# A change to a kernel

A Trainium2 kernel in raw Bass. Each change is traced through the code before it is run; then its result is given, and at the end why.

## The inputs

The reference program's inputs, by name, type and shape:

~~~text
L0_attn_hidden_states: float32 [4, 256, 512]
L0_attn_Wqkv: float32 [512, 544]
L0_attn_Wo: float32 [512, 512]
L0_ffn_router_w: float32 [512, 16]
L0_ffn_router_b: float32 [16]
L0_ffn_router_bias: float32 [16]
L0_ffn_ew1: float32 [16, 512, 128]
L0_ffn_eb1: float32 [16, 128]
L0_ffn_ew2: float32 [16, 512, 128]
L0_ffn_eb2: float32 [16, 128]
L0_ffn_ew3: float32 [16, 128, 512]
L0_ffn_eb3: float32 [16, 512]
L0_ffn_sw1: float32 [512, 256]
L0_ffn_sb1: float32 [256]
L0_ffn_sw2: float32 [512, 256]
L0_ffn_sb2: float32 [256]
L0_ffn_sw3: float32 [256, 512]
L0_ffn_sb3: float32 [512]
~~~

## The kernel

This version passes the check below. Parts that the changes do not touch are left out, as marked.

~~~python
from contextlib import ExitStack
import numpy as np
import concourse.bass as bass
from concourse import mybir
from concourse.alu_op_type import AluOpType as ALU
F32 = mybir.dt.float32
BF16 = mybir.dt.bfloat16
I32 = mybir.dt.int32
U32 = mybir.dt.uint32
ACT = mybir.ActivationFunctionType
AX_X = mybir.AxisListType.X
ds = bass.ds
P = 128
BATCH, SEQ, DIM = 4, 256, 512
TOKENS = BATCH * SEQ
NT = TOKENS // P
KC = DIM // P
# ... lines 18 to 26 left out
LEAD = 5
LAST = LEAD
BIASED = 3
DVE_TURNED = (5, 7)
LN_AT = (None, None, 4, 3)
EARLY = 2
JP = 32
HEADS, HD = 32, 16
# ... lines 35 to 46 stand in the diff
EPART = (0, 1, 2, 0, 1, 0)
GROWS = len(GPART) * (E + 1)
C_ID, C_IOTA, C_PIDX, C_ROW, C_PART, C_END = 0, 128, 256, 257, 273, 275
B_UP, B_ONE, B_ID, B_MASK, B_SEL, B_END = 0, 128, 256, 384, 512, 1024
def bf16_parts(a):
    parts, rest = [], a.astype(np.float64)
    for _ in range(3):
        bits = rest.astype(np.float32).view(np.uint32)
# ... lines 55 to 59 left out
def shape_constants():
# ... lines 61 to 74 left out
    for c in range(4):
        const_b[:, B_SEL + c * P:B_SEL + (c + 1) * P] = i[:, None] == (i // 32 * 32 + 2 * c + i % 2)[None, :]
    slopes = (2.0 ** (-2.0 ** (-(np.log2(HEADS) - 3)))) ** np.arange(1, HEADS + 1, dtype=np.float64)
    slopes = slopes.astype(np.float32).astype(np.float64)
    pos = np.arange(SEQ, dtype=np.float64)
    rows_q = np.concatenate([
        np.broadcast_to(bf16_parts(slopes)[:, :, None], (3, HEADS, SEQ)),
        bf16_parts(-slopes[:, None] * pos[None, :])])
    at = np.arange(SEQ)
    steps = [(t, n) for t in range(QT) for n in range(1, STEPS + 1)]
    step_q = np.stack([np.where((at // P == t) & (at % P // STEP < n), NEG, 0.0) for t, n in steps])
    step_k = np.stack([(at // P == t) & (at % P // STEP == n) for t, n in steps])
    rows_q = np.concatenate([rows_q, np.broadcast_to(step_q[:, None, :], (len(steps), HEADS, SEQ))]).astype(np.float32)
    rows_k = np.concatenate([np.tile(pos, (3, 1)), np.ones((3, SEQ)), step_k, np.ones((3, SEQ))])
    rows_k = np.repeat(rows_k[:, None, :], BATCH, 1).astype(np.float32)
    return {"const_f": const_f, "const_b": const_b, "rows_q": np.ascontiguousarray(rows_q), "rows_k": rows_k}
def build(nc, x_in, wqkv_in, wo_in, rw_in, rb_in, rbias_in, ew1, eb1, ew2, eb2, ew3, eb3,
          sw1, sb1, sw2, sb2, sw3, sb3, const_f, const_b, rows_q, rows_k, out):
    with ExitStack() as ctx:
        def sb(name, shape, dt=F32):
            return ctx.enter_context(nc.sbuf_tensor(name, shape, dt))
        sems = {}
        def sem(name):
            if name not in sems:
                sems[name] = ctx.enter_context(nc.semaphore(name))
# ... lines 100 to 107 stand in the diff
        w3 = sb("w3", [P, E, DIM])
        turns = sb("turns", [P, KC * (DIM + 2 * HD)])
        sw12 = turns[:, 0:KC * 2 * SHARED].rearrange("p (c f) -> p c f", c=KC)
        wkv = turns[:, KC * 2 * SHARED:].rearrange("p (c f) -> p c f", c=KC)
        turns2 = sb("turns2", [P, KC * DIM])
        sw3s = turns2[:, 0:SHARED // P * DIM].rearrange("p (c d) -> p c d", d=DIM)
        wo = turns2[:].rearrange("p (c d) -> p c d", d=DIM)
        xg_first = turns2[:, SHARED // P * DIM:].rearrange("p (c d) -> p c d", d=DIM)
        rw = sb("rw", [P, KC, 2 * E])
        cf = sb("cf", [P, C_END])
        cb = sb("cb", [P, B_END], BF16)
# ... lines 119 to 122 left out
        e3x = sb("e3x", [GROWS, DIM], BF16)
# ... lines 124 to 131 left out
        ident = cf[:, C_ID:C_ID + P]
        iota = cf[:, C_IOTA:C_IOTA + P]
        upper = cb[:, B_UP:B_UP + P]
        ones = cb[:, B_ONE:B_ONE + P]
        identb = cb[:, B_ID:B_ID + P]
        mask = cb[:, None, B_MASK:B_MASK + P].to_broadcast([P, 2, P])
# ... lines 138 to 140 left out
        def view(kind, shape, dt=F32, at=None):
            n = int(np.prod(shape[1:]))
            words = n if dt != BF16 else (n + 1) // 2
            if at is None:
                at = used[kind]
                used[kind] += words
                assert used[kind] <= WORDS, (kind, used[kind])
            v = arena[0:shape[0], at:at + words]
# ... lines 149 to 155 left out
        xn = view("ffn", [P, NT, DIM])
        yg = view("ffn", [P, NT, CHOICES, DIM], at=0)
# ... lines 158 to 169 left out
        xg = view("ffn", [P, 2, DIM])
        xgT = view("ffn", [P, 2, KC, P])
        onehot_p = view("ffn", [P, CHOICES * NT, P], BF16, at=xg_at)
        onehot_j = view("ffn", [P, CHOICES * NT, 2, JP], BF16, at=xg_at + CHOICES * NT * P // 2)
        jcmp = view("ffn", [E, JP, E], at=xg_at + CHOICES * NT * P // 2 + CHOICES * NT * JP)
        ysb = view("ffn", [P, 3, DIM])
# ... lines 176 to 207 left out
        qside = view("att", [P, 2, HEADS, SEQ], BF16)
        kT = view("att", [P, BATCH, SEQ], BF16)
        kp_at = used["att"]
        kp = view("att", [HD, 3, SEQ], BF16)
        odd = view("att", [P, SEQ])
        m3 = view("att", [P, 2, 3, HEADS // 2])
        mr = view("att", [HEADS, P])
        mp = view("att", [HEADS, 3, P], BF16)
        vv = view("att", [P, BATCH, QT, 2 * HD + 2])
        sums = (view("att", [P, SEQ], at=kp_at), view("att", [P, SEQ], at=used["att"]))
        kvT = view("att", [2 * HD, SEQ])
        used["att"] = max(used["att"], early)
        aT = [view("att", [P, KC, SEQ]) for _ in range(2)]
        xa = [a.rearrange("p c t -> p (c t)").rearrange("p (t d) -> p t d", t=QT) for a in aT[::-1]]
        xaT0 = view("att", [P, KC, SEQ])
        rest_of = xaT0[:, 0]
        inverse = xaT0[:, 1:3].rearrange("p c t -> p (c t)")[:, 0:3 * SEQ // 2].bitcast(BF16).rearrange("p (k t) -> p k t", k=3)
        pr_at = used["att"]
        pr = view("att", [P, 2, 2, 3 * 2 * P])
        xaT = (xaT0, view("att", [P, KC, SEQ], at=pr_at))
        rb = view("att", [P, 2, SEQ], at=pr_at + KC * SEQ)
        qp = view("att", [P, 3, KC, SEQ], BF16, at=pr_at + 2 * 3 * 2 * P)
        def pr_blocks(par, pair):
            return pr[:, par, pair, :].rearrange("p (n h q) -> p n h q", n=3, h=2)
        ps = ctx.enter_context(nc.psum_tensor("ps", [P, 8, 512], F32))
# ... lines 233 to 237 left out
        PS_ST, PS_S, PS_O, PS_A = 0, 4, 6, 7
        def z_bank(t):
            return PS_HT if t == 7 else PS_Y + t % 2
        def bc(ap, shape):
            return ap.to_broadcast(shape)
        e3f = xgT[0:GROWS, 0].rearrange("p c q -> p (c q)")
        e3t = xgT[0:GROWS, 1].rearrange("p c q -> p (c q)")
# ... lines 245 to 251 stand in the diff
            at = sum(c for counts in FIRST_COUNTS[:i] for c in counts)
            half = at + FIRST_COUNTS[i][0]
# ... lines 254 to 270 stand in the diff
                nc.sync.dma_start(xn_dram[t * P:(t + 1) * P, :], xn[:, t, :]).then_inc(sem("xn_out"), 16)
            if f == 1:
                nc.sync.wait_ge(sem("a_wo"), NT)
                nc.sync.dma_start(sw3s, sw3.rearrange("(c p) d -> p c d", p=P)).then_inc(sem("wo_in"), 16)
            if f == 0:
                for e in range(0, E, EG):
                    for part in range(2):
# ... lines 278 to 280 left out
            if f == 0:
                nc.sync.dma_start(wkv, wqkv_in[:, DIM:].rearrange("(c p) n -> p c n", p=P)).then_inc(sem("wqkv_in"), 16)
# ... lines 283 to 292 left out
            if f == 0:
                nc.sync.dma_start(wq, wqkv_in[:, 0:DIM].rearrange("(c p) n -> p c n", p=P)).then_inc(sem("wqkv_in"), 16)
# ... lines 295 to 299 left out
                nc.sync.wait_ge(sem("s_z"), NT)
                for g in range(2):
                    nc.sync.dma_start(wo[g::2], wo_in.rearrange("(c g p) n -> g p c n", g=2, p=P // 2)[g]).then_inc(sem("wo_in"), 16)
        def att_sp():
            sp = nc.sync
            def outs(b, items=range(len(ITEMS))):
                for n in items:
# ... lines 307 to 328 stand in the diff
                heads = slice(half * HEADS // 2, (half + 1) * HEADS // 2)
                rows = [slice(q * HEADS // 2, (q + 1) * HEADS // 2) for q in range(QT)]
                sp.wait_ge(sem("m_parts"), 2 * b + half + 1)
                sp.dma_start(m_dram[p, :, half].rearrange("k r q -> r k q"), mp[:]).then_inc(sem("m_out"), 16)
                sp.wait_ge(sem("m_out"), 16 * (2 * b + half + 1))
                for q in range(QT):
                    sp.dma_start(qside[R_MAX:ROWS, p, heads, q * P:(q + 1) * P], m_dram[p, :, half, rows[q], :]).then_inc(sem(f"m_in{half}"), 16)
            outs(0, (0, 1, 2, 3))
            sp.wait_ge(sem("comb"), NT // 2)
            q_rows(0, 0, HEADS // 2)
            outs(0, (4,))
            outs(1, (0, 1))
            q_rows(0, HEADS // 2, HEADS)
            outs(1, (2, 3, 4))
            sp.wait_ge(sem("comb"), NT)
            q_rows(1, 0, HEADS)
# ... lines 345 to 348 left out
            def sums_of_even(p):
                b, c = p // KC, p % KC
                last = b + 1 == BATCH
                sp.wait_ge(sem("oT"), 2 * p + 1)
                if last and c == 1:
                    sp.wait_ge(sem("inverse"), b)
                if last and c >= 2:
                    sp.wait_ge(sem("normed"), 2 * b + c - 1)
                into, rows = (sums[(c + 1) % 2], slice(0, P, 2)) if last else (sums[b % 2], slice(2 * c, P, 32) if c else slice(0, P, 2))
                sp.dma_start(into[rows], aT[b % 2][rows.start + 1::rows.step, c]).then_inc(sem(f"even_sums{p % 2}"), 16)
            def odd_in(p):
                b, c = p // KC, p % KC
                last = b + 1 == BATCH
                sp.wait_ge(sem("oT"), 2 * p + 2)
                into, rows = (sums[(c + 1) % 2], slice(0, P, 2)) if last else (sums[b % 2], slice(2 * c, P, 32) if c else slice(0, P, 2))
                sp.dma_start(into[rows.start + 1::rows.step], odd[rows]).then_inc(sem(f"odd_in{p % 2}"), 16)
                sp.wait_ge(sem(f"even_sums{p % 2}"), 16 * (p // 2 + 1))
                sp.dma_start(aT[b % 2][1::2, c], odd[1::2]).then_inc(sem(f"odd_in{p % 2}"), 16)
            for b in range(BATCH):
                sums_of_even(4 * b)
                odd_in(4 * b)
                sums_of_even(4 * b + 1)
                if b + 2 < BATCH:
                    q_rows(b + 2, 0, HEADS // 2)
                odd_in(4 * b + 1)
                if b + 1 < BATCH:
                    m_rows(b + 1, 0)
# ... lines 376 to 384 stand in the diff
        def _(sp):
            for n in range(0, NT, 2):
                sp.dma_start(x[:, n:n + 2, :], x_in[n * P:(n + 2) * P, :].rearrange("(t p) d -> p t d", p=P)).then_inc(sem(f"x_in{n // 2}"), 16)
            sp.wait_ge(sem("pool_set"), 1)
            sp.dma_start(rw[:, :, 0:E], rw_in.rearrange("(c p) e -> p c e", p=P)).then_inc(sem("small_in"), 16)
            sp.dma_start(rbc[:, 0, :], rb_in.partition_broadcast(P)).then_inc(sem("small_in"), 16)
            sp.dma_start(rbc[:, 1, :], rbias_in.partition_broadcast(P)).then_inc(sem("small_in"), 16)
            sp.dma_start(shb[:, 0, :], sb1.rearrange("(c p) -> p c", p=P), allow_slow_non_contiguous=True).then_inc(sem("shb_in"), 16)
            sp.dma_start(shb[:, 1, :], sb2.rearrange("(c p) -> p c", p=P), allow_slow_non_contiguous=True).then_inc(sem("shb_in"), 16)
            for n in range(len(EPART)):
                sp.dma_start(e3f[n * E:(n + 1) * E, :], eb3).then_inc(sem("e3_in"), 16)
            sp.dma_start(e3f[len(EPART) * E:, :], sb3.partition_broadcast(len(EPART))).then_inc(sem("e3_in"), 16)
            sp.dma_start(eb[:, 0:INTER], eb1).then_inc(sem("bias_in"), 16)
            sp.dma_start(eb[:, INTER:], eb2).then_inc(sem("bias_in"), 16)
            experts_in(sp, 0, 1)
# ... lines 400 to 402 left out
            for t in range(NT):
                sp.wait_ge(sem("comb"), NT + t + 1)
                sp.dma_start(out[t * P:(t + 1) * P, :], x[:, t, :]).then_inc(sem("stored"), 16)
            sp.wait_ge(sem("stored"), 16 * NT)
        def bias_parts():
# ... lines 408 to 415 left out
            for n in range(2):
                link(pool.tensor_copy(e3x[:], e3f))
                link(pool.tensor_scalar(e3t, e3x[:], cf[0:GROWS, C_PART + n:C_PART + n + 1], None, ALU.mult))
                link(pool.tensor_tensor(e3f, e3f, e3t, ALU.subtract))
            link(pool.tensor_copy(e3x[:], e3f))
        def gate_parts(f):
# ... lines 422 to 427 left out
            def part(n, count=1):
                return gparts[:, :, n * E:(n + count) * E].rearrange("p t (n e) -> p t n e", e=E)
# ... lines 430 to 436 left out
        def ln_rstd(f, n):
            nc.gpsimd.wait_ge(sem("var"), 2 * f + n + 1)
            at = slice(LN[f][n][0], LN[f][n][-1] + 1)
            nc.gpsimd.tensor_tensor(rstd[:, at], varE[:, at], neghalf[:, at], ALU.pow).then_inc(sem("rstd"), 1)
        def ffn_pool(f):
# ... lines 442 to 473 left out
            last = [pool.to_reg(2 * rest + k + 1) for k in range(LAST)]
            for k, done in enumerate(last):
# ... lines 476 to 485 left out
        def att_pool():
            pool = nc.gpsimd
            def parts(b, n):
                c, i = ITEMS[n], len(ITEMS) * b + n
                r, low = (rb[:, i % 2], qp[:, :, c, :]) if c is not None else (rb[0:HD, i % 2], kp)
# ... lines 491 to 499 left out
            def maxima_parts(b, half):
                n = 2 * b + half
                pool.wait_ge(sem("m_copy"), n + 1)
                if n >= 1:
                    pool.wait_ge(sem("m_out"), 16 * n)
                link(pool.tensor_copy(mp[:, 0, :], mr[:]))
                link(pool.tensor_tensor(mr[:], mr[:], mp[:, 0, :], ALU.subtract))
                link(pool.tensor_copy(mp[:, 1, :], mr[:]))
                pool.tensor_tensor(mp[:, 2, :], mr[:], mp[:, 1, :], ALU.subtract).then_inc(sem("m_parts"), 1)
# ... lines 509 to 511 left out
            pool.dma_start(qside[R_REST:R_MAX, 0], rows_q).then_inc(sem("rows_in"), 16)
            pool.dma_start(kT[R_REST:ROWS], rows_k).then_inc(sem("rows_in"), 16)
# ... lines 514 to 524 left out
            pool.dma_start(qside[R_REST:R_MAX, 1], rows_q).then_inc(sem("rows1_in"), 16)
# ... lines 526 to 530 left out
            def later_zero(n):
                for pair in range(2):
                    pool.wait_ge(sem("exp"), 2 * n + pair + 1)
                    diagonal = pr_blocks(n % 2, pair)[:, 0:3:2]
                    pool.affine_select(diagonal, diagonal, [[0, 2], [0, 2], [1, P]], ALU.is_ge, 0.0,
                                       base=0, channel_multiplier=-1).then_inc(sem("sel"), 1)
            def inverse_rest(b):
                pool.wait_ge(sem("inv_high"), b + 1)
                link(pool.tensor_tensor(rest_of, sums[b % 2], inverse[:, 0], ALU.subtract))
                link(pool.tensor_copy(inverse[:, 1], rest_of))
            def inverse_low():
                pool.tensor_tensor(inverse[:, 2], rest_of, inverse[:, 1], ALU.subtract).then_inc(sem("inverse"), 1)
            for b in range(BATCH):
                more = b + 1 < BATCH
                for q in range(HEADS // 4):
# ... lines 546 to 548 left out
                    if q == 4 and more:
                        maxima_parts(b + 1, 0)
                    if q == 2 and b >= 1 and more:
                        inverse_rest(b - 1)
                    if q == 3 and b >= 1 and more:
# ... lines 554 to 559 left out
        def _(pool):
            pool.memset(rw[:], 0.0).then_inc(sem("pool_set"), 1)
            pool.dma_start(cb[:], const_b).then_inc(sem("cb_in"), 16)
# ... lines 563 to 569 left out
        def xn_bank(f, t):
            return (PS_XT if f == 0 else PS_S) + t % 2
# ... lines 572 to 576 left out
        def ffn_act(f):
# ... lines 578 to 594 left out
            def shared(first, last):
                for t in range(first, last):
# ... lines 597 to 607 left out
            first = [expert(j) for j in range(3)]
# ... lines 609 to 622 left out
            def weights_copy(j, par, e):
                if not (type(j) is int and j < 2):
                    act.wait_ge(sem(f"gu{f}"), j - 1)
                act.copy(wj[:, par].rearrange("p c f -> p (c f)"), w12[:, ds(e, 1)].rearrange("p a c f -> p (a c f)")).then_inc(sem(f"wj{f}"), 1)
            weights_copy(0, 0, first[0])
            weights_copy(1, 1, first[1])
# ... lines 629 to 635 left out
            weights_copy(2, 0, first[2])
# ... lines 637 to 654 left out
        def att_act():
            act = nc.scalar
            def xa_copy(b, tiles):
                if b >= 2:
                    act.wait_ge(sem("a_q"), KC * (b - 1))
                    act.wait_ge(sem("a_k"), b - 1)
                for t in tiles:
                    act.wait_ge(sem("a_xt"), QT * b + t + 1)
                    act.copy(xaT[b % 2][:, :, t * P:(t + 1) * P],
                             ps[:, xa_bank(b, t), :].rearrange("p (c q) -> p c q", c=KC)).then_inc(sem("a_xaT"), 1)
            def item(b, n):
                c = ITEMS[n]
# ... lines 667 to 673 stand in the diff
                else:
                    act.wait_ge(sem("a_q"), KC * b + c + 1)
                    if b >= 1:
                        act.wait_ge(sem(f"q_out{c}"), 16 * b)
                    act.copy(qp[:, 0, c, :], ps[:, PS_ST + c, 0:SEQ]).then_inc(sem("q1"), 1)
            def outputs(n):
                p = n // 2
                b, c = p // KC, p % KC
                act.wait_ge(sem("pv"), n + 1)
                if n % 2 == 0:
                    if b >= 2 and c == 0:
                        act.wait_ge(sem("a_wo"), QT * (b - 1))
                    act.copy(aT[b % 2][:, c, :], ps[:, PS_O, 0:SEQ]).then_inc(sem("oT"), 1)
                else:
                    if p >= 1:
                        act.wait_ge(sem(f"odd_in{(p - 1) % 2}"), 32 * ((p - 1) // 2 + 1))
                    act.copy(odd[:], ps[:, PS_O, 0:SEQ]).then_inc(sem("oT"), 1)
            def maxima_copy(b, half):
                n = 2 * b + half
# ... lines 693 to 699 stand in the diff
                    act.wait_ge(sem("inverted"), 2 * b)
                act.copy(inverse[:, 0], sums[b % 2]).then_inc(sem("inv_high"), 1)
            def exps(n):
                if n == 0:
                    act.wait_ge(sem("a_q"), KC * BATCH)
                    act.wait_ge(sem("a_k"), BATCH)
                    act.wait_ge(sem("parts"), len(ITEMS) * BATCH)
                if n == 1:
                    for c in range(KC):
                        act.wait_ge(sem(f"q_out{c}"), 16 * BATCH)
                if n >= 2:
                    act.wait_ge(sem("pv"), n - 1)
                for pair in range(2):
                    act.wait_ge(sem("st_done"), 2 * n + pair + 1)
                    bank = PS_ST + 2 * pair
# ... lines 715 to 726 left out
            for b in range(BATCH):
                for q in range(HEADS // 4):
# ... lines 729 to 764 left out
        def ln_stats(f, n):
# ... lines 766 to 775 left out
            at = slice(tiles[0], tiles[-1] + 1)
            dve.tensor_scalar(varE[:, at], mv[:, at, 1], EPS, None, ALU.add).then_inc(sem("var"), 1)
        def ln_rows(f, t):
            dve = nc.vector
            dve.wait_ge(sem("rstd"), 2 * f + 1 + [t in tiles for tiles in LN[f]].index(True))
            dve.tensor_scalar(xn[:, t, :], x[:, t, :], mv[:, t, 0:1], rstd[:, t:t + 1],
                              ALU.subtract, ALU.mult).then_inc(sem("xn"), 1)
        def ffn_dve(f):
            dve = nc.vector
            count = [0]
            chain = sem(f"chain{f}")
            def link(ins):
                count[0] += 1
                ins.then_inc(chain, 1)
                dve.wait_ge(chain, count[0])
            def shared_h(t):
# ... lines 792 to 796 left out
                dve.scalar_tensor_tensor(out=hidden[t // 2 % 2][:, t % 2, :], in0=ps[:, PS_GU + t % 2, SHARED:],
                                         scalar=shb[:, 1, t % 2:t % 2 + 1], in1=sg[:, t % 2, :],
                                         op0=ALU.add, op1=ALU.mult).then_inc(sem("s_h"), 1)
# ... lines 800 to 829 left out
            def scores():
# ... lines 831 to 833 left out
                link(dve.tensor_tensor(t16[:], t16[:], bc(red[:, :, None], [P, NT, E]), ALU.mult))
                link(dve.tensor_tensor(sc[:], t16[:], bc(rbc[:, 1:2, :], [P, NT, E]), ALU.add))
            def groups(between):
# ... lines 837 to 850 left out
                link(dve.tensor_scalar(keep[:], keep[:], -NEG, NEG, ALU.mult, ALU.add))
# ... lines 852 to 854 left out
            def experts():
# ... lines 856 to 862 left out
                dve.tensor_scalar(hv[:], etop[:, :, 0:CHOICES], 0.5, None, ALU.mult)
# ... lines 864 to 871 left out
            def weights_needed():
                link(dve.tensor_tensor(later[:], iota[0:1, EG:E:EG], bc(jexf[0:1, 4:5], [1, E // EG - 1]), ALU.is_le))
                dve.tensor_scalar(need[:], later[:], 48.0, 1.0, ALU.mult, ALU.add).then_inc(sem("need"), 1)
            def slots(between):
# ... lines 876 to 911 left out
                link(dve.tensor_scalar(onehot_j[:, :, 0, :], onehot_j[:, :, 1, :], cf[:, C_PIDX:C_PIDX + 1], None, ALU.mult))
                dve.tensor_tensor(onehot_j[:, :, 1, :], onehot_j[:, :, 1, :], bc(cf[:, C_ROW:C_ROW + n, None], [P, n, JP]),
                                  ALU.mult).then_inc(sem("onehot"), 1)
# ... lines 915 to 921 left out
            def shared_x(t):
                dve.wait_ge(sem("s_z"), NT * f + t + 1)
                dve.scalar_tensor_tensor(out=x[:, t, :], in0=ps[:, z_bank(t), :], scalar=0.5, in1=x[:, t, :],
                                         op0=ALU.mult, op1=ALU.add).then_inc(sem("s_x"), 1)
            def pairs_x(t):
# ... lines 927 to 931 left out
                link(dve.scalar_tensor_tensor(out=x[:, t, :], in0=yg[:, t, 0, :], scalar=hv[:, t, 0:1], in1=x[:, t, :],
                                              op0=ALU.mult, op1=ALU.add))
                dve.scalar_tensor_tensor(out=x[:, t, :], in0=yg[:, t, 1, :], scalar=hv[:, t, 1:2], in1=x[:, t, :],
                                         op0=ALU.mult, op1=ALU.add).then_inc(sem("comb"), 1)
            def biases_x(t):
                dve.wait_ge(sem("c"), BIASED * f + t + 1)
                dve.wait_ge(sem("s_x"), NT * f + t + 1)
                dve.scalar_tensor_tensor(out=x[:, t, :], in0=ps[:, PS_XT + t % 2, :], scalar=0.5, in1=x[:, t, :],
                                         op0=ALU.mult, op1=ALU.add).then_inc(sem("biased"), 1)
# ... lines 941 to 967 left out
            def gated(j, par):
                dve.wait_ge(sem(f"silu{f}"), j + 1)
                dve.scalar_tensor_tensor(out=hj[:, par, :], in0=ps[:, PS_GU + par, P:2 * P], scalar=ebj[:, 1, ds(j, 1)], in1=sg[:, par, 0:P],
                                         op0=ALU.add, op1=ALU.mult).then_inc(sem(f"h{f}"), 1)
            def rows_out(j, par, first=False):
                dve.wait_ge(sem(f"y{f}"), j + 1)
                if not first:
# ... lines 975 to 987 left out
            rows_out(0, 0, first=True)
            gated(2, 0)
            rows_out(1, 1, first=True)
# ... lines 991 to 1027 left out
        def att_norm(b):
            dve = nc.vector
            dve.wait_ge(sem("a_rstd"), b + 1)
            if b >= 2:
                dve.wait_ge(sem("a_xt"), QT * (b - 1))
            for q in range(QT):
                t = QT * b + q
                dve.tensor_scalar(xa[b % 2][:, q, :], x[:, t, :], mv[:, t, 0:1], rstd[:, t:t + 1],
                                  ALU.subtract, ALU.mult).then_inc(sem("a_xn"), 1)
        def att_dve(pairs_x, shared_h, shared_x):
            dve = nc.vector
            link = link_a
            def rest(b, n):
# ... lines 1041 to 1043 left out
                if c is None:
                    dve.wait_ge(sem("kvT"), b + 1)
                    dve.scalar_tensor_tensor(out=rb[0:HD, i % 2], in0=kvT[0:HD, :], scalar=HD ** -0.5, in1=kp[:, 0, :],
                                             op0=ALU.mult, op1=ALU.subtract).then_inc(sem("rest"), 1)
                else:
                    dve.wait_ge(sem("q1"), KC * b + c + 1)
                    dve.tensor_tensor(rb[:, i % 2], ps[:, PS_ST + c, 0:SEQ], qp[:, 0, c, :], ALU.subtract).then_inc(sem("rest"), 1)
            def values(b):
                dve.wait_ge(sem("a_v"), b + 1)
                dve.tensor_copy(vv[:, b, :, 1:2 * HD:2], ps[:, PS_A, SEQ:SEQ + QT * 2 * HD].rearrange("p (t d) -> p t d", t=QT)[:, :, HD:]).then_inc(sem("v_in"), 1)
            def maxima(b, h, bank):
                if b >= 1 and h % (HEADS // 2) == 0:
                    dve.wait_ge(sem("m_t"), 2 * (b - 1) + h // (HEADS // 2) + 1)
                dve.wait_ge(sem("s_done"), HEADS * b + h + 1)
                dve.tensor_reduce(m3[:, h // (HEADS // 2), :, h % (HEADS // 2)], ps[:, bank, 0:3 * P].rearrange("p (n k) -> p n k", n=3),
                                  AX_X, ALU.max).then_inc(sem("s_max"), 1)
            def maxima_joined(b, half):
                dve.wait_ge(sem("s_max"), HEADS * b + (half + 1) * HEADS // 2)
                dve.tensor_tensor(m3[:, half, 1], m3[:, half, 1], m3[:, half, 2], ALU.max).then_inc(sem("m_nm"), 1)
            def invert(b):
                for par in range(2):
                    dve.wait_ge(sem(f"even_sums{par}"), 32 * (b + 1))
                    dve.wait_ge(sem(f"odd_in{par}"), 64 * (b + 1))
                link(dve.reciprocal(sums[b % 2], sums[b % 2]))
                split(b)
            def invert_half(b, half):
                if half == 0:
                    for par in range(2):
                        dve.wait_ge(sem(f"even_sums{par}"), 32 * (b + 1))
                        dve.wait_ge(sem(f"odd_in{par}"), 64 * (b + 1))
                at = sums[b % 2][:, half * P:(half + 1) * P]
                dve.reciprocal(at, at).then_inc(sem("a_inv"), 1)
            def split(b):
                link(dve.tensor_copy(inverse[:, 0], sums[b % 2]))
                link(dve.tensor_tensor(rest_of, sums[b % 2], inverse[:, 0], ALU.subtract))
                link(dve.tensor_copy(inverse[:, 1], rest_of))
# ... lines 1080 to 1087 stand in the diff
                dve.wait_ge(sem(f"odd_in{p % 2}"), 32 * (p // 2 + 1))
                s = sums[(c + 1) % 2]
                dve.reciprocal(s, s).then_inc(sem("a_rec"), 1)
                dve.wait_ge(sem("a_rec"), c + 1)
                dve.tensor_tensor(aT[b % 2][:, c, :], aT[b % 2][:, c, :], s, ALU.mult).then_inc(sem("normed"), 1)
            def residual(b, t):
                dve.wait_ge(sem("a_wo"), QT * b + t + 1)
                at = QT * b + t
                dve.tensor_tensor(x[:, at, :], ps[:, at_bank(b, t), :], x[:, at, :], ALU.add).then_inc(sem("att_x"), 1)
            def row_stats(t):
                dve.wait_ge(sem("att_x"), t + 1)
# ... lines 1099 to 1131 left out
            for b in (2, 3):
                for n in range(len(ITEMS)):
                    early_heads, late_heads = first_heads(b, n)
                    for h in early_heads:
                        maxima(0, h, PS_S + 1 + h % 2)
                    maxima(0, late_heads[0], PS_S + 1 + late_heads[0] % 2)
                    rest(b, n)
                    for h in late_heads[1:]:
                        maxima(0, h, PS_S + 1 + h % 2)
# ... lines 1141 to 1144 left out
            for b in range(BATCH):
                more = b + 1 < BATCH
                for q in range(HEADS // 4):
# ... lines 1148 to 1150 left out
                    if q == 4 and more:
                        maxima_joined(b + 1, 0)
                    if more:
                        maxima(b + 1, 4 * q, PS_S)
                        maxima(b + 1, 4 * q + 1, PS_S + 1)
                    if q == 2 and b >= 1:
                        if more:
# ... lines 1158 to 1160 left out
                    if q == 7 and b >= 1 and more:
                        residual(b - 1, 0)
                    if q == 4 and not more:
                        normalise(b - 1, 1)
                    if q in (5, 7) and not more:
                        normalise_last(q // 2 - 2)
                    if q == 6 and not more:
# ... lines 1168 to 1170 left out
                    if more:
                        maxima(b + 1, 4 * q + 2, PS_S)
                        maxima(b + 1, 4 * q + 3, PS_S + 1)
                    if q == 1 and b >= 1 and more:
                        invert_half(b - 1, 0)
                    if q == 3 and not more:
                        normalise(b - 1, 0)
                    if q == 4 and b >= 1 and more:
                        normalise(b - 1, 0)
                    if q == 5 and b >= 1 and more:
                        normalise(b - 1, 1)
                    if q == 7 and b >= 1:
                        row_stats(QT * (b - 1))
                    if q == (3 if more else 1) and b >= 2:
                        row_stats(QT * (b - 2) + 1)
                        ln_stats(1, b - 2)
                    if b + 1 == BATCH and q in (3, 4, 5, 6):
                        if q == 3:
                            dve.wait_ge(sem("st_done"), HEADS // 2 * b)
                        ln_rows(1, q - 3)
                    if b + 1 == BATCH and q == 7:
                        residual(b - 1, 1)
                        row_stats(QT * (b - 1) + 1)
# ... lines 1194 to 1198 left out
            for t in range(QT):
                residual(BATCH - 1, t)
            for t in range(QT):
                row_stats(QT * (BATCH - 1) + t)
# ... lines 1203 to 1206 left out
        def xn_turn(f, t):
# ... lines 1208 to 1211 left out
            for c in range(KC):
                ins = pe.transpose(ps[:, xn_bank(f, t), c * P:(c + 1) * P], xn[:, t, c * P:(c + 1) * P], ident)
            ins.then_inc(sem("xt"), 1)
        def shared_up(f, t, parts=(0, 1)):
            pe = nc.tensor
            pair, half = t // 2, t % 2
            if t >= 2:
                pe.wait_ge(sem("s_h"), NT * f + t - 1)
            for part in parts:
                cols = slice(part * SHARED + half * P, part * SHARED + half * P + P)
                o = ps[:, PS_GU + half, part * SHARED:(part + 1) * SHARED].rearrange("p (t q) -> p t q", t=2)
# ... lines 1223 to 1226 left out
        def ffn_pe(f):
# ... lines 1228 to 1244 left out
            def logits():
                pe.wait_ge(sem("lgT"), f + 1)
                for t in range(2):
                    ins = pe.transpose(ps[:, PS_MISC, t * P:(t + 1) * P], lgT[:, t * P:(t + 1) * P], ident)
# ... lines 1249 to 1323 left out
            def turn(j, par, n):
                first = type(j) is int and j in (2, 3)
                pe.wait_ge(sem(f"xg{f}_{j if first else par}"), n)
                rows = xg_first if first else xg
                for c in range(KC):
                    ins = pe.transpose(ps[:, PS_XT + par, c * P:(c + 1) * P], rows[:, par, c * P:(c + 1) * P], ident)
# ... lines 1330 to 1332 left out
            def up(j, par, before=None):
                pe.wait_ge(sem(f"xgT{f}"), j + 1)
                pe.wait_ge(sem(f"wj{f}"), j + 1)
                if before is not None:
# ... lines 1337 to 1342 left out
            def down(j, par, e, before=None):
                pe.wait_ge(sem(f"h{f}"), j + 1)
                if before is not None:
# ... lines 1346 to 1348 left out
            turn(0, 0, 16)
            turn(1, 1, 16)
            pe.wait_ge(sem("s_h"), NT * f + FIRST)
            up(0, 0)
            turn(2, 0, 16)
# ... lines 1354 to 1356 left out
            turn(3, 1, 16)
            up(2, 0, 1)
            down(1, 1, expert(1))
            turn(4, 0, 32)
            up(3, 1, 2)
            down(2, 0, expert(2), 1)
            with pe.Fori(0, rest) as i:
                e3 = expert(2 * i + 3)
                turn(2 * i + 5, 1, 16 * i + 32)
# ... lines 1366 to 1368 left out
                turn(2 * i + 6, 0, 16 * i + 48)
# ... lines 1370 to 1382 left out
        def att_pe(shared_down):
            pe = nc.tensor
            pe.wait_ge(sem("s_x"), NT - 2)
            def xa_turn(b, t):
                pe.wait_ge(sem("a_xn"), QT * b + t + 1)
                if b >= 1:
                    pe.wait_ge(sem("a_xaT"), QT * b + t if b >= 2 else QT)
                for c in range(KC):
                    ins = pe.transpose(ps[:, xa_bank(b, t), c * P:(c + 1) * P], xa[b % 2][:, t, c * P:(c + 1) * P], ident)
                ins.then_inc(sem("a_xt"), 1)
            def q_product(b, c, chunks=range(KC)):
                if 0 in chunks:
                    pe.wait_ge(sem("a_xaT"), QT * (b + 1))
# ... lines 1396 to 1399 left out
                for k in chunks:
                    ins = pe.matmul(ps[:, PS_ST + c, 0:SEQ], wq[:, k, c * P:(c + 1) * P], xaT[b % 2][:, k, :], start=(k == 0), stop=(k == KC - 1))
                if KC - 1 in chunks:
                    ins.then_inc(sem("a_q"), 1)
            def kv_product(b, chunks=range(KC)):
                if 0 in chunks and b >= 1:
                    pe.wait_ge(sem("v_in"), b)
                for k in chunks:
                    ins = pe.matmul(ps[0:2 * HD, PS_A, 0:SEQ], wkv[:, k, :], xaT[b % 2][:, k, :], start=(k == 0), stop=(k == KC - 1))
                if KC - 1 in chunks:
                    ins.then_inc(sem("a_k"), 1)
            def v_turn(b):
                pe.wait_ge(sem("kvT"), b + 1)
                for q in range(QT):
                    ins = pe.transpose(ps[:, PS_A, SEQ + q * 2 * HD:SEQ + (q + 1) * 2 * HD], kvT[:, q * P:(q + 1) * P], cf[0:2 * HD, C_ID:C_ID + 2 * HD])
                ins.then_inc(sem("a_v"), 1)
            def scores(b, h, bank):
                p = b % 2
                n = HEADS * b + h
                if n >= 2:
                    pe.wait_ge(sem("s_max"), HEADS if b == 1 and h < 2 else n - 1)
                if h % (HEADS // 2) == 0:
                    half = h // (HEADS // 2)
                    if (b, half) != (1, 1):
                        pe.wait_ge(sem(f"q_in{p}{half}"), Q_INS[half] * (b // 2 + 1 if half == 0 or p == 0 else 1))
                o = ps[:, bank, :]
                pe.matmul(o.rearrange("p (n k) -> p n k", k=P)[:, 0:3:2, :], identb, mask, start=True, stop=True)
                pe.matmul(o[:, 0:P], qside[0:R_MAX, p, h, 0:P], kT[0:R_MAX, b, 0:P], start=False, stop=True, skip_group_check=True)
                pe.matmul(o[:, P:3 * P], qside[0:R_MAX, p, h, P:2 * P], kT[0:R_MAX, b, :], start=False, stop=True,
                          skip_group_check=True).then_inc(sem("s_done"), 1)
            def scores_t(b, g):
                n = 16 * b + g
                if n >= 2:
                    pe.wait_ge(sem("exp"), n - 1)
                if g % 8 == 0:
                    pe.wait_ge(sem(f"m_in{g // 8}"), 32 * (b + 1))
                p = b % 2
                bank = PS_ST + 2 * (g % 2)
                pe.matmul(ps[:, bank, :].rearrange("p (t h q) -> p h t q", t=QT, h=2), kT[0:ROWS, b, 0:P],
                          qside[0:ROWS, p, 2 * g:2 * g + 2, :].rearrange("r h (t q) -> r h t q", t=QT), start=True, stop=True)
                pe.matmul(ps[:, bank + 1, 0:2 * P], kT[0:ROWS, b, P:2 * P], qside[0:ROWS, p, 2 * g:2 * g + 2, P:2 * P],
                          start=True, stop=True).then_inc(sem("st_done"), 1)
            def weigh(n):
                b = n // 8
                pe.wait_ge(sem("sel"), 2 * n + 2)
                if n >= 1:
                    pe.wait_ge(sem("oT"), n)
                for k in range(QT):
                    for h in range(4):
                        o = ps[32 * h:32 * h + 32, PS_O, k * P:SEQ].rearrange("p (t q) -> p t q", q=P)
                        ins = pe.matmul(o, vv[:, b, k, 1 - n % 2:1 - n % 2 + 2 * HD], pr_blocks(n % 2, h // 2)[:, k * QT:(k + 1) * QT - k, h % 2, :],
# ... lines 1451 to 1466 stand in the diff
                pe.wait_ge(sem("normed"), 2 * b + 2 if b + 1 < BATCH else 2 * b + c + 1)
                ins = pe.matmul(ps[:, at_bank(b, t), :], aT[b % 2][:, c, t * P:(t + 1) * P], wo[:, c, :], start=(c == 0), stop=(c == KC - 1))
                if c == KC - 1:
                    ins.then_inc(sem("a_wo"), 1)
            def first_scores(heads):
                for h in heads:
                    if h == 0:
                        pe.wait_ge(sem("a_xaT"), QT * 2)
                        pe.wait_ge(sem("rows_in"), 32)
                    scores(0, h, PS_S + 1 + h % 2)
            for t in range(QT):
# ... lines 1478 to 1480 left out
            for b in range(BATCH):
                for n, c in enumerate(ITEMS):
                    product = (lambda chunks: kv_product(b, chunks)) if c is None else (lambda chunks: q_product(b, c, chunks))
# ... lines 1484 to 1491 left out
                    if (b, n) == (3, 1):
                        max_turn(0, 0)
# ... lines 1494 to 1501 left out
            pe.wait_ge(sem("v_in"), BATCH)
            pe.wait_ge(sem("rest"), len(ITEMS) * BATCH)
            for b in range(BATCH):
                more = b + 1 < BATCH
                for q in range(HEADS // 4):
                    n = 8 * b + q
                    if (b, q) == (0, 0):
# ... lines 1509 to 1516 stand in the diff
                    if more:
                        scores(b + 1, 4 * q + 1, PS_S + 1)
                    if q in (3, 4) and not more:
                        inverse_rows(b - 1, q - 3)
                    if q in (4, 5) and b >= 1 and more:
                        inverse_rows(b - 1, q - 4)
                    if q == 6 and b >= 1 and more:
                        out_part(b - 1, 0, 0)
                        out_part(b - 1, 0, 1)
                    if more:
                        scores(b + 1, 4 * q + 2, PS_S)
                    scores_t(b, 2 * q + 1)
                    if more:
                        scores(b + 1, 4 * q + 3, PS_S + 1)
                    if n == 1:
                        pe.wait_ge(sem("s_max"), HEADS)
# ... lines 1533 to 1546 stand in the diff
                            out_part(b - 1, 0, 2)
                            out_part(b - 1, 0, 3)
                        if q == 7:
                            pe.wait_ge(sem("att_x"), QT * (b - 1) + 1)
                            for c in range(KC):
                                out_part(b - 1, 1, c)
# ... lines 1553 to 1563 stand in the diff
            xn_turn(1, 0)
            weigh(last)
            for t in range(1, 4):
                xn_turn(1, t)
            pe.wait_ge(sem("oT"), last + 1)
            out_part(BATCH - 1, 0, 1)
            for c in range(KC - 2):
                out_part(BATCH - 1, 1, c)
            for t in range(QT):
# ... lines 1573 to 1575 left out
            for t in range(QT):
# ... lines 1577 to 1588 left out
def kernel(**inputs):
# ... lines 1590 to 1597 left out
    for name, a in named.items():
        if name == 'L0_attn_hidden_states':
            a = a.reshape(TOKENS, DIM)
        arrays[f"in_{name}_dram"] = a
        args.append(nc.dram_tensor(f"in_{name}_dram", a.shape, _mybir.dt.from_np(a.dtype), kind="ExternalInput").ap())
    args.append(nc.dram_tensor("out_0_dram", (TOKENS, DIM), _mybir.dt.float32, kind="ExternalOutput").ap())
    build(nc, *args)
    r = _run(nc, [arrays], core_ids=[0])
    return r.results[0]["out_0_dram"].reshape(BATCH, SEQ, DIM)
~~~

## The check

Each version is built for the chip and then run in the instruction-level simulator with its race detector on. The run must end, and the outputs must be finite and agree with the reference within bounds. A version can fail by a data race, a semaphore race, a deadlock, NaN or inf, wrong values, a read of memory that it has not written, or a refusal by the build. The simulator fills memory that was never written with NaN and refuses most reads of bytes that still belong to an earlier tile.

## Change 1, to the kernel above

~~~diff
--- before.py
+++ after.py
@@ -35,12 +35,10 @@
 QT = SEQ // P
 NEG = -1e30
 EPS = 1e-5
-QPART = (0, 0, 0, 1, 1, 2)
-KPART = (0, 1, 2, 0, 1, 0)
+QPART = (0, 0, 1)
 STEP = 16
 STEPS = P // STEP - 1
-SPREAD = len(QPART)
-R_REST = SPREAD * HD
+R_REST = 2 * 3 * HD
 R_MAX = R_REST + 6 + QT * STEPS
 ROWS = R_MAX + 3
 GPART = (0, 0, 0, 1, 1, 2)
@@ -100,8 +98,8 @@
             return sems[name]
         xn_dram = nc.dram_tensor("xn_dram", (TOKENS, DIM), F32).ap()
         y_dram = nc.dram_tensor("y_dram", (ROWS_Y, DIM), F32).ap()
-        q_dram = nc.dram_tensor("q_dram", (BATCH, 3, DIM, SEQ), BF16).ap()
-        k_dram = nc.dram_tensor("k_dram", (BATCH, HD, len(KPART), SEQ), BF16).ap()
+        q_dram = nc.dram_tensor("q_dram", (BATCH, HEADS, HD, 3, SEQ), BF16).ap()
+        k_dram = nc.dram_tensor("k_dram", (BATCH, 2, HD, 3, SEQ), BF16).ap()
         m_dram = nc.dram_tensor("m_dram", (2, 3, 2, HEADS, P), BF16).ap()
         x = sb("x", [P, NT, DIM])
         w12 = sb("w12", [P, E, KC, 2 * INTER])
@@ -245,7 +243,7 @@
         block = ctx.enter_context(nc.Block())
         LN = ((range(0, NT // 2), range(NT // 2, NT)), tuple(range(QT * b, QT * (b + 1)) for b in range(BATCH)))
         ITEMS = (0, 1, None, 2, 3)
-        K_RUNS = ((0, 3), (3, 2), (5, 1))
+        K_STORES = 3
         FIRST_COUNTS = ((1, 2),) * 8 + ((2, 2),) * 2
         def first_heads(b, n):
             i = len(ITEMS) * (b - 2) + n
@@ -254,17 +252,17 @@
             return range(at, half), range(half, half + FIRST_COUNTS[i][1])
         def xa_bank(b, t):
             return PS_S + t if b < 2 else PS_S
-        def m_bank(b, half):
-            return PS_S if (b, half) == (0, 0) else PS_A
+        ps_turned = ps[0:HEADS, PS_S, 3 * P:4 * P]
+        ps_inverse = (ps[:, PS_A, :].rearrange("p (c t) -> p c t", c=2), ps[:, PS_ST + 1:PS_ST + 4:2, SEQ:2 * SEQ])
         def at_bank(b, t):
             return PS_S + 1 - t if b + 2 == BATCH else PS_O if b + 1 == BATCH and t == 1 else PS_A
-        Q_INS = (16 * (len(QPART) + 1), 16 * len(QPART))
+        Q_INS = (16 * (2 + len(QPART)), 16 * (1 + len(QPART)))
         def experts_in(eng, e, part):
             w = (ew1, ew2)[part]
             eng.dma_start(w12[:, e:e + EG, :, part * INTER:(part + 1) * INTER].rearrange("p e c f -> p (e c) f"),
                           w[e:e + EG].rearrange("e (c p) f -> p (e c) f", p=P)).then_inc(sem(f"ew_in{e // EG}"), 16)
         def k_rows(eng, b):
-            eng.dma_start(kT[0:R_REST, b], k_dram[b].rearrange("d r t -> (d r) t")).then_inc(sem(f"q_in{b % 2}0"), 16)
+            eng.dma_start(kT[0:R_REST, b], k_dram[b].rearrange("g d r t -> (g d r) t")).then_inc(sem(f"q_in{b % 2}0"), 16)
         def ffn_sp(f):
             for t in range(NT):
                 nc.sync.wait_ge(sem("xn"), NT * f + t + 1)
@@ -307,22 +305,25 @@
                     c = ITEMS[n]
                     sp.wait_ge(sem("parts"), len(ITEMS) * b + n + 1)
                     if c is None:
-                        for at, count in K_RUNS:
-                            sp.dma_start(k_dram[b, :, at:at + count], kp[:, 0:count]).then_inc(sem("k_out"), 16)
+                        sp.dma_start(k_dram[b, 0], kp[:, 0:1].to_broadcast([HD, 3, SEQ])).then_inc(sem("k_out"), 16)
+                        sp.dma_start(k_dram[b, 1, :, 0:2], kp[:, 1:3]).then_inc(sem("k_out"), 16)
+                        sp.dma_start(k_dram[b, 1, :, 2], kp[:, 1]).then_inc(sem("k_out"), 16)
                     else:
-                        sp.dma_start(q_dram[b, :, c * P:(c + 1) * P, :].rearrange("k p t -> p k t"), qp[:, :, c, :]).then_inc(sem(f"q_out{c}"), 16)
+                        sp.dma_start(q_dram[b, c * 8:(c + 1) * 8].rearrange("h d k t -> (h d) k t"), qp[:, :, c, :]).then_inc(sem(f"q_out{c}"), 16)
             def q_rows(b, first, last):
                 p = b % 2
                 for c in range(first // 8, last // 8):
                     sp.wait_ge(sem(f"q_out{c}"), 16 * (b + 1))
                 if b >= 2:
                     sp.wait_ge(sem("st_done"), HEADS // 2 * (b - 2) + last // 2)
-                for r in range(len(QPART)):
-                    sp.dma_start(qside[r:R_REST:SPREAD, p, first:last],
-                                 q_dram[b, QPART[r], first * HD:last * HD].rearrange("(h d) t -> d h t", d=HD)
+                sp.dma_start(qside[0:3 * HD, p, first:last], q_dram[b, first:last].rearrange("h d k t -> (d k) h t")
+                             ).then_inc(sem(f"q_in{p}{0 if first == 0 else 1}"), 16)
+                for r in range(3):
+                    sp.dma_start(qside[3 * HD + r:R_REST:3, p, first:last],
+                                 q_dram[b, first:last, :, QPART[r]].rearrange("h d t -> d h t")
                                  ).then_inc(sem(f"q_in{p}{0 if first == 0 else 1}"), 16)
                 if first == 0:
-                    sp.wait_ge(sem("k_out"), 16 * len(K_RUNS) * (b + 1))
+                    sp.wait_ge(sem("k_out"), 16 * K_STORES * (b + 1))
                     k_rows(sp, b)
             def m_rows(b, half):
                 p = b % 2
@@ -376,9 +377,9 @@
                 sums_of_even(4 * b + 2)
                 odd_in(4 * b + 2)
                 sums_of_even(4 * b + 3)
-                odd_in(4 * b + 3)
                 if b + 2 < BATCH:
                     q_rows(b + 2, HEADS // 2, HEADS)
+                odd_in(4 * b + 3)
                 if b + 1 < BATCH:
                     m_rows(b + 1, 1)
         @block.sync
@@ -667,7 +668,7 @@
                 if c is None:
                     act.wait_ge(sem("a_k"), b + 1)
                     if b >= 1:
-                        act.wait_ge(sem("k_out"), 16 * len(K_RUNS) * b)
+                        act.wait_ge(sem("k_out"), 16 * K_STORES * b)
                         act.wait_ge(sem("a_v"), b)
                     act.mul(kp[:, 0, :], ps[0:HD, PS_A, 0:SEQ], HD ** -0.5)
                     act.copy(kvT[:], ps[0:2 * HD, PS_A, 0:SEQ]).then_inc(sem("kvT"), 1)
@@ -693,7 +694,7 @@
                 act.wait_ge(sem("m_t"), n + 1)
                 if n >= 1:
                     act.wait_ge(sem("m_parts"), n)
-                act.mul(mr[:], ps[0:HEADS, m_bank(b, half), 0:P], -1.0).then_inc(sem("m_copy"), 1)
+                act.mul(mr[:], ps_turned, -1.0).then_inc(sem("m_copy"), 1)
             def inverse_high(b):
                 act.wait_ge(sem("a_inv"), 2 * (b + 1))
                 if b >= 1:
@@ -1080,8 +1081,8 @@
                 dve.tensor_tensor(inverse[:, 2], rest_of, inverse[:, 1], ALU.subtract).then_inc(sem("inverse"), 1)
             def normalise(b, half):
                 dve.wait_ge(sem("inverted"), 2 * b + half + 1)
-                two = aT[b % 2][:, 2 * half:2 * half + 2].rearrange("p c t -> p (c t)")
-                dve.tensor_tensor(two, ps[:, PS_A, :], two, ALU.mult).then_inc(sem("normed"), 1)
+                two = aT[b % 2][:, 2 * half:2 * half + 2]
+                dve.tensor_tensor(two, ps_inverse[half], two, ALU.mult).then_inc(sem("normed"), 1)
             def normalise_last(c):
                 p, b = KC * (BATCH - 1) + c, BATCH - 1
                 dve.wait_ge(sem(f"even_sums{p % 2}"), 16 * (p // 2 + 1))
@@ -1451,16 +1452,19 @@
                                         start=(k == 0), stop=True, skip_group_check=True)
                 ins.then_inc(sem("pv"), 1)
             def max_turn(b, half):
-                pe.wait_ge(sem("m_nm"), 2 * b + half + 1)
-                pe.transpose(ps[0:HEADS, m_bank(b, half), 0:P], m3[:, half, 0:QT].rearrange("p t h -> p (t h)"), ident).then_inc(sem("m_t"), 1)
+                n = 2 * b + half
+                pe.wait_ge(sem("m_nm"), n + 1)
+                if n >= 1:
+                    pe.wait_ge(sem("m_copy"), n)
+                pe.transpose(ps_turned, m3[:, half, 0:QT].rearrange("p t h -> p (t h)"), ident).then_inc(sem("m_t"), 1)
             def inverse_rows(b, half):
                 pe.wait_ge(sem("inverse"), b + 1)
-                pe.wait_ge(sem("m_copy"), min(2 * b + 4 + half, 2 * BATCH))
-                if half == 1:
-                    pe.wait_ge(sem("normed"), 2 * b + 1)
+                if b >= 1:
+                    pe.wait_ge(sem("att_x"), QT * b)
+                    pe.wait_ge(sem("normed"), 2 * b)
                 for c in (2 * half, 2 * half + 1):
                     for k in range(3):
-                        ins = pe.matmul(ps[:, PS_A, c % 2 * SEQ:(c % 2 + 1) * SEQ], cb[:, B_SEL + c * P:B_SEL + (c + 1) * P], inverse[:, k],
+                        ins = pe.matmul(ps_inverse[half][:, c % 2], cb[:, B_SEL + c * P:B_SEL + (c + 1) * P], inverse[:, k],
                                         start=(k == 0), stop=(k == 2))
                 ins.then_inc(sem("inverted"), 1)
             def out_part(b, t, c):
@@ -1509,8 +1513,6 @@
                         pe.wait_ge(sem("rows1_in"), 16)
                     if (b, q) == (1, 1):
                         pe.wait_ge(sem("wo_in"), 32)
-                    if (b, q) == (0, 0):
-                        pe.wait_ge(sem("m_copy"), 1)
                     if more:
                         scores(b + 1, 4 * q, PS_S)
                     scores_t(b, 2 * q)
@@ -1533,14 +1535,8 @@
                     if n >= 1:
                         weigh(n - 1)
                     if q == 0:
-                        if b >= 2:
-                            pe.wait_ge(sem("att_x"), QT * (b - 1))
                         max_turn(b, 1)
                     if q == 4 and more:
-                        if b == 0:
-                            pe.wait_ge(sem("m_copy"), 2)
-                        else:
-                            pe.wait_ge(sem("normed"), 2 * b - 1)
                         max_turn(b + 1, 0)
                     if b >= 1 and more:
                         if q == 6:
@@ -1553,11 +1549,11 @@
                     if not more:
                         if q == 5:
                             pe.wait_ge(sem("s_max"), HEADS * BATCH)
+                            pe.wait_ge(sem("m_copy"), 2 * BATCH)
                         if q in (5, 6):
                             for c in range(KC):
                                 out_part(b - 1, q - 5, c)
                         if q == 7:
-                            pe.wait_ge(sem("m_copy"), 2 * b + 2)
                             out_part(b, 0, 0)
             last = 8 * BATCH - 1
             pe.wait_ge(sem("att_x"), QT * (BATCH - 1))
~~~

### Trace

1. Hunks, in order.
- `QPART`, `KPART`, `SPREAD`: a new spread of score rows; `R_REST = 2 * 3 * HD`.
- `q_dram` and `k_dram` get new layouts.
- `K_STORES = 3` replaces `K_RUNS`.
- `m_bank` goes. `ps_turned` is bank 4, columns 384:512, partitions 0-31. `ps_inverse` is bank 7 for half 0, and columns 256:512 of banks 1 and 3 for half 1. `Q_INS` and `k_rows` change.
- `outs`, `q_rows`: new DMAs, counted on `q_in*`, `q_out*`, `k_out`.
- SP issues `q_rows(b + 2, 16, 32)` before `odd_in(4b + 3)`.
- ACT: the `k_out` wait, and `maxima_copy` reads `ps_turned`.
- DVE: `normalise` reads `ps_inverse[half]`.
- PE: `max_turn` and `inverse_rows` get new targets and waits.
- PE loop: waits on `m_copy`, `att_x` and `normed` are removed; one `m_copy` wait is added at q = 5 of the last batch.

2. Do the products still match? `R_REST` is 96 before and after. kT rows 0-47 are (d, r) with part k0 three times, from `kp[:, 0:1].to_broadcast([HD, 3, SEQ])`. Rows 48-95 hold k1, k2, k1. qside rows 0-47 are `(d k)`: q0, q1, q2. Rows 48+3d+r hold q0, q0, q1. The pairs are q0k0, q1k0, q2k0, q0k1, q0k2, q1k1, the same six as before. The slice `3 * HD + r:R_REST:3` gives 16 rows for r = 0 (48..93) and r = 2 (50..95). In `(h d) k t` the strides 3·HD·SEQ and 3·SEQ merge into 128 rows. Every shape agrees, and a broadcast DMA source is allowed: the Trainium skill's DMA page lets a source repeat. Closed.

3. Do the counts meet? Half 0 gets 1 + 3 q loads and 1 k load: 80, and `16 * (2 + 3)` is 80. Half 1 gets 4 loads: 64, and `16 * (1 + 3)` is 64. `q_rows(1, 0, HEADS)` posts 80 on `q_in10`; b = 3 brings it to 160, the wait for b = 3, half 0. `q_in11` is raised only for b = 3, to 64, and the wait there is 64·1. `k_out` rises by 48 per batch, as `16 * K_STORES` says. Closed.

4. Can the SP swap deadlock? `q_rows(b + 2, 16, 32)` waits for `st_done >= 16b + 16`, reached at q = 7 of batch b. `odd_in(4b + 3)` waits for `oT >= 8b + 8`, which comes from `weigh(8b + 7)`, issued at q = 0 of batch b+1. The earlier event is now waited for first. No cycle.

5. Are bytes of `ps_turned` overwritten? `scores` writes only columns 0:384 of bank 4: the mask at 0:128 and 256:384, then 0:128 and 128:384. `start=True` clears bits in the bank, not data, and each `scores` group is issued without another PE write between. A second transpose waits for `m_copy >= n`. `out_part(2, 1, c)` fills all of bank 4 at q = 6, after `pe.wait_ge(sem("m_copy"), 2 * BATCH)` at q = 5. The first `max_turn(0, 0)` comes after `q_product(3, 0)`, which waits for `a_xaT >= 8`, so the full-bank `xa` reads are over. By bytes this closes.

6. Are bytes of `ps_inverse` safe? Half 0 in bank 7 follows `att_x >= QT * b`, so the residuals of earlier batches have read it; `out_part(b, 0, 0)` waits for `normed >= 2b + 2`. Half 1 lies at columns 256:512 of banks 1 and 3, where `scores_t` writes only 0:256. For b ≥ 1, `normed >= 2 * b` orders rewriting. `residual(b - 2, 1)` must precede `row_stats(QT * (b - 2) + 1)`, which DVE issues at q = 3 (q = 1 in the last batch), so PE's wait at q = 4 (q = 3) is met. By bytes this closes too.

7. Are banks safe, though? The Trainium skill's PSUM page says that two different engines accessing one bank and 32-partition quadrant at once collide, even on disjoint columns and even if both read, and that the hardware does not arbitrate; it says to guard by bank × quadrant. So every new sharing of a bank needs an order, not merely disjoint columns.

8. Bank 4, DVE read against PE transpose. Take b = 0, q = 0. PE issues `scores(1, 2, PS_S)`, `scores_t(0, 1)`, `scores(1, 3, PS_S + 1)`, then `max_turn(0, 1)` into bank 4, partitions 0-31. DVE runs `maxima(1, 2, PS_S)`, reading bank 4, all partitions, columns 0:384, once `s_done >= 35`. What holds the transpose until that read ends? `scores(1, 3)` has n = 35 and waits for `s_max >= 34`, that is heads 0 and 1 of batch 1. Head 2 would need 35. `max_turn` waits for `m_nm >= 2` and `m_copy >= 1`; neither follows the reduction of head 2, since `m_nm` for that half needs only `s_max >= 32`. There is no `weigh` at n = 0. No printed line orders the pair.

9. Bank 4, ACT read against PE scores. After `max_turn(0, 1)`, ACT runs `act.mul(mr[:], ps_turned, -1.0)`, reading bank 4. PE's next bank-4 write is `scores(1, 4, PS_S)` at q = 1. Its wait is `s_max >= 35`, raised by DVE, and nothing there depends on `m_copy >= 2`. The first `m_copy` wait after it is in `max_turn(1, 0)` at q = 4. Also, the diff deletes `if (b, q) == (0, 0): pe.wait_ge(sem("m_copy"), 1)`, which stood in front of `scores(1, 0, PS_S)`. For that first write, n = 32 and the wait is `s_max >= 31`. `scores(1, 0)` also waits for `q_in10`, and its loads wait on `q_out*` and `k_out` in the printed lines. The call site of ACT's copy is left out, so no order can be claimed from it; the semaphores PE waits on do not contain it.

10. Before the change, turns other than (0, 0) went to bank 7, which `scores` never touches, with `att_x`, `m_copy` and `normed` waits around them. The (0, 0) turn in bank 4 was guarded by the deleted wait. The sharing in steps 8 and 9 is therefore new.

11. Banks 1 and 3. At q = 5 of batch b = 1, PE issues `scores_t(1, 10)` into banks 0 and 1, then `inverse_rows(0, 1)` into banks 1 and 3. Once `st_done` rises, ACT's `exps` take that score, part of which is in bank 1. `inverse_rows` waits only for `inverse`, with b = 0 skipping the rest, so its write to bank 1 may meet ACT's read. Then `scores_t(1, 11)` writes bank 3 while DVE's `normalise(0, 1)` reads banks 1 and 3; its wait is on `exp`, not on `normed`. The exact read in `exps` is left out, but the DVE operand `ps_inverse[half]` is printed.

12. Other operands: `normalise` has one PSUM input and one in SBUF, which is legal on VectorE; the transpose output stays in one bank, and each matmul of `inverse_rows` writes 256 fp32 columns of one bank. Nothing here for the build to refuse.

13. Weighing. Values, counts, byte hazards and progress close. What does not close is bank sharing: first `scores(1, 0, PS_S)` against ACT's copy and `max_turn(0, 1)` against `maxima(1, 2, PS_S)`, then the inverse banks 1 and 3. The check counts a PSUM bank conflict as a data race. The remaining doubt is whether its detector works by bank or by overlapping bytes; by bytes alone the version would be clean. The forecast is a data race on bank 4 near the start of the attention loop.

Verdict before the run: it fails with a data race (chance of passing: 35 in 100).

### Result

The version failed with a data race.

~~~text
PsumBankConflict: PSUM bank conflict (core 0): PE WRITE(ps) and the earlier DVE READ(ps) both use PSUM bank 4, partitions 0-31, and nothing orders them: the earlier instruction is DVE instruction #284 and engine PE is only synchronized with DVE instructions through #283.
Prior Instruction I-2883 : DVE TensorReduce wait:S[s_done]>=35 out=[dt.float32@arena_set+9346:[[16672, 128], [16, 3]]] in=[dt.float32@ps_set+2048:[[4096, 128], [128, 3], [1, 128]]] op=AluOpType.max axis=AxisListType.X  update:S[s_max]++1
Current Instruction I-4428 :  PE Matmult wait:S[m_copy]>=1 out=[dt.float32@ps_set+2432:[[4096, 32], [1, 128]]] in=[dt.float32@cf_set:[[275, 128], [1, 128]], dt.float32@arena_set+9392:[[16672, 128], [1, 32]]] start_tensor_calc=True stop_tensor_calc=True is_transpose=True tile_size=(128, 32) tile_position=(0, 0)  update:S[m_t]++1
~~~

## Trying a fix

Step 8 names it: `max_turn(0, 1)` (I-4428, `ps_set+2432`, `m_copy>=1`) meets `maxima(1, 2, PS_S)` (I-2883, `ps_set+2048`, `s_done>=35`) in bank 4. Repair must order sharers by bank, including steps 9 and 11; bank 7 with its old guards avoids `scores` and `scores_t` traffic.

~~~diff
--- before.py
+++ after.py
@@ -253,6 +253,7 @@
         def xa_bank(b, t):
             return PS_S + t if b < 2 else PS_S
-        ps_turned = ps[0:HEADS, PS_S, 3 * P:4 * P]
-        ps_inverse = (ps[:, PS_A, :].rearrange("p (c t) -> p c t", c=2), ps[:, PS_ST + 1:PS_ST + 4:2, SEQ:2 * SEQ])
+        def ps_turned(b, half):
+            return ps[0:HEADS, PS_S if (b, half) == (0, 0) else PS_A, 3 * P:4 * P]
+        ps_inverse = (ps[:, PS_A, :].rearrange("p (c t) -> p c t", c=2),) * 2
         def at_bank(b, t):
             return PS_S + 1 - t if b + 2 == BATCH else PS_O if b + 1 == BATCH and t == 1 else PS_A
@@ -695,5 +696,5 @@
                 if n >= 1:
                     act.wait_ge(sem("m_parts"), n)
-                act.mul(mr[:], ps_turned, -1.0).then_inc(sem("m_copy"), 1)
+                act.mul(mr[:], ps_turned(b, half), -1.0).then_inc(sem("m_copy"), 1)
             def inverse_high(b):
                 act.wait_ge(sem("a_inv"), 2 * (b + 1))
@@ -1457,10 +1458,10 @@
                 if n >= 1:
                     pe.wait_ge(sem("m_copy"), n)
-                pe.transpose(ps_turned, m3[:, half, 0:QT].rearrange("p t h -> p (t h)"), ident).then_inc(sem("m_t"), 1)
+                pe.transpose(ps_turned(b, half), m3[:, half, 0:QT].rearrange("p t h -> p (t h)"), ident).then_inc(sem("m_t"), 1)
             def inverse_rows(b, half):
                 pe.wait_ge(sem("inverse"), b + 1)
-                if b >= 1:
-                    pe.wait_ge(sem("att_x"), QT * b)
-                    pe.wait_ge(sem("normed"), 2 * b)
+                pe.wait_ge(sem("m_copy"), min(2 * b + 4 + half, 2 * BATCH))
+                if half == 1:
+                    pe.wait_ge(sem("normed"), 2 * b + 1)
                 for c in (2 * half, 2 * half + 1):
                     for k in range(3):
@@ -1514,4 +1515,6 @@
                     if (b, q) == (1, 1):
                         pe.wait_ge(sem("wo_in"), 32)
+                    if (b, q) == (0, 0):
+                        pe.wait_ge(sem("m_copy"), 1)
                     if more:
                         scores(b + 1, 4 * q, PS_S)
@@ -1536,6 +1539,10 @@
                         weigh(n - 1)
                     if q == 0:
+                        if b >= 2:
+                            pe.wait_ge(sem("att_x"), QT * (b - 1))
                         max_turn(b, 1)
                     if q == 4 and more:
+                        if b >= 1:
+                            pe.wait_ge(sem("normed"), 2 * b - 1)
                         max_turn(b + 1, 0)
                     if b >= 1 and more:
~~~

Only turn (0, 0) stays in bank 4, and `m_copy >= 1` again precedes `scores(1, 0, PS_S)`. Later turns and both inverse halves take bank 7, serialized by `att_x`, `m_copy` and `normed` as in the passing kernel. The new layouts, loads and SP order remain. The extra `m_copy >= n` waits are already implied through `m_in0` and `m_in1`, so a cycle is unlikely. The chief doubt is an untested hazard in the later `q_rows` loads. Chance of passing: 90 in 100.

The patched version passed the check.

The pass confirms that bank placement and order were the fault; the PSUM hunks were tested together, not singly, and the patched version was not run on a chip. The patch cures the fault, steps 9 and 11 included. It gives up the separate places for later turns and the second inverse half, whose writing again waits for `normed`. The new layouts, loads and SP order stay and pass, which settles the forecast's doubt about `q_rows`.

## Why change 1 failed

The deciding rule, one engine per bank and quadrant at a time, is in the message and on the Trainium skill's PSUM page. That page measured `PSUM_COLLISION` and wrong reads even on disjoint columns, so on a chip, where the two accesses overlap in time, the run would raise that error and the reduction could read wrong values. Before the change, this turn went to `PS_A`, which `scores` never uses.

The trace in hindsight. The forecast was right. Step 8 decided it, with the exact pair and counts.

Step 9 is false in "the wait is `s_max >= 31`": for b = 1, h < 2 the code gives `HEADS`, 32. Its "the semaphores PE waits on do not contain it" rests on ACT's left-out call site; PE's `rest` wait before the loop may contain it. Step 10's "is therefore new" does not hold for the (0, 0) turn, which was in bank 4 before; its guard was removed. Step 13 is false in "first `scores(1, 0, PS_S)`": the report fell on `max_turn(0, 1)`, which PE issues later.

The result settles step 13's doubt: the detector goes by bank. Of step 9, `scores(1, 0)` and ACT's copy of half 0 both ran before the reported turn, and no conflict was reported for them. The pair of step 9 with `scores(1, 4)` and the pairs of step 11 (partly on left-out `exps` lines) come later, and the failing run did not reach them. The patched version leaves none of them unguarded: it restores the wait for `m_copy >= 1`, moves every turn but (0, 0) into `PS_A`, and puts both inverse halves there, the second behind `normed`.

To carry over. When a change parks a PSUM result in spare columns of a bank in use, check that every other engine's access to that bank and quadrant is ordered with the new write and its read, since disjoint columns do not help.
